# A change to a kernel

A Trainium2 kernel in raw Bass. Each change is traced through the code before it is run; then its result is given, and at the end why.

## The inputs

From the reference program:

~~~python
kernel_name = 'mk_lm_tower_d1_tok_ids1024_r4_bd6b4f'
~~~

The reference program's inputs, by name, type and shape:

~~~text
x: int32 [64, 128]
L0_tok_tw0: float32 [64, 256]
L0_tok_tw1: float32 [448, 256]
L0_tok_tw2: float32 [3584, 256]
L0_tok_tw3: float32 [46161, 256]
L0_tok_ts0: float32 [1, 256]
L0_tok_ts1: float32 [1, 256]
L0_tok_ts2: float32 [1, 256]
L0_tok_ts3: float32 [1, 256]
L0_attn_norm1_w: float32 [256]
L0_attn_in_proj_w: float32 [1064, 256]
L0_attn_conv_w: float32 [544, 1, 4]
L0_attn_conv_b: float32 [544]
L0_attn_A_param: float32 [8, 16]
L0_attn_dt_bias: float32 [8]
L0_attn_D_skip: float32 [8]
L0_attn_out_proj_w: float32 [256, 512]
L0_attn_out_proj_b: float32 [256]
L0_attn_norm2_w: float32 [256]
L0_attn_fc1_w: float32 [1024, 256]
L0_attn_fc1_b: float32 [1024]
L0_attn_fc2_w: float32 [256, 1024]
L0_attn_fc2_b: float32 [256]
L0_ffn_weight_int8: int8 [256, 256]
L0_ffn_weight_scale: float32 [256, 1]
L0_ffn_bias: float32 [256]
~~~

## The kernel

This version passes the check below. Parts that the changes do not touch are left out, as marked.

~~~python
from contextlib import ExitStack
import concourse.bass as bass
from concourse import mybir
from concourse.alu_op_type import AluOpType as ALU
ACT = mybir.ActivationFunctionType
AX = mybir.AxisListType
F32 = mybir.dt.float32
BF16 = mybir.dt.bfloat16
I32 = mybir.dt.int32
I8 = mybir.dt.int8
P = 128
SEQS, LEN, D = 64, 128, 256
KD = D // P
G = 4
GROUPS = SEQS // G
TOK = G * LEN
DIN, NST, HEADS, HP = 512, 16, 8, 64
UT = DIN // P
FF = 4 * D
FT = FF // P
SMALL = 2 * NST
TAPS = 4
HG = 2
CH = 2
CL = LEN // CH
SC = G * CH
LANES = HG * SC
# ... lines 28 to 48 left out
        self.sem, self.per = sem, per
    def at(self, g, k=None):
        return g * self.per + (self.per if k is None else k)
def build(nc, a, out):
    with ExitStack() as ctx:
        def sb(name, shape, dt=F32):
            return ctx.enter_context(nc.sbuf_tensor(name, shape, dt))
        def sem(name):
            return ctx.enter_context(nc.semaphore(name))
# ... lines 58 to 60 left out
        w_in = sb("w_in", [P, KD, 2 * DIN + 2 * SMALL])
# ... lines 62 to 84 left out
        def c(name, i=0, rows=slice(0, P)):
            return cols[rows, where[name][0] + i:where[name][0] + i + 1]
# ... lines 87 to 89 left out
        bank = [ctx.enter_context(nc.psum_tensor(f"bank{i}", [P, 512], F32)) for i in range(8)]
        tb, sbk, pj = bank[0:2], bank[2:4], bank[4:8]
# ... lines 92 to 119 left out
        with ExitStack() as part:
            def tmp(name, shape, dt=F32):
                return part.enter_context(nc.sbuf_tensor(name, shape, dt))
# ... lines 123 to 158 left out
            def _(sp):
                sp.dma_start(ids[:], a["ids_t"]).then_inc(ids_in, 16)
                sp.dma_start(ts4[:], a["ts"]).then_inc(const_in, 16)
                sp.dma_start(tsb[:], a["ts_rows"]).then_inc(const_in, 16)
                sp.dma_start(cols[:], a["cols"]).then_inc(const_in, 16)
                sp.dma_start(ident[:], a["ident"]).then_inc(const_in, 16)
                for n, (src, np_, nr, _) in enumerate(tiles):
                    if n >= RING:
                        sp.wait_ge(tile_read, n - RING + 1)
                    sp.dma_start(ring[n % RING][0:np_, 0:nr, :], src).then_inc(rows_in[n % RING], 16)
                for dst, name in LATE:
                    sp.dma_start(dst[:], a[name]).then_inc(w_late, 16)
# ... lines 171 to 181 left out
            def _(act):
                for dst, name in WEIGHTS:
                    act.dma_start(dst[:], a[name]).then_inc(weight_in, 16)
# ... lines 185 to 193 left out
                for q in range(QUADS):
# ... lines 195 to 198 left out
                    act.activation(hot4[:, q % 2, :], bank[2 + q % 2][0:4, :], ACT.Copy).then_inc(hot_rows, 1)
# ... lines 200 to 238 left out
            def _(dve):
# ... lines 240 to 261 left out
                dve.tensor_scalar(cn("omega"), small[:, 2:4], 0.5, None, ALU.mult)
                dve.tensor_scalar(cn("neg_omega"), small[:, 2:4], -0.5, None, ALU.mult)
# ... lines 264 to 323 left out
                for i in (1, 2, 3):
                    for dst, s in ((0, small[:, 12 + i:13 + i]), (1, small[:, 8 + i:9 + i])):
                        first = hot[:, :, 0] if i == 1 else tok[:, dst, :]
                        last = dve.scalar_tensor_tensor(tok[:, dst, :], hot[:, :, i], s, first, ALU.mult, ALU.add)
# ... lines 328 to 330 left out
        LEAD = 3
        stage = ctx.enter_context(ExitStack())
        def sb(name, shape, dt=F32):
            return stage.enter_context(nc.sbuf_tensor(name, shape, dt))
        xr = sb("xr", [P, G, D])
        xT = sb("xT", [P, KD, TOK])
# ... lines 337 to 341 left out
        bc = sb("bc", [P, LEN])
        bsq = sb("bsq", [P, LEN])
        nrm = sb("nrm", [P, LEN])
        bcd = sb("bcd", [P, LEN])
        dt = sb("dt", [P, LEN])
        soft = sb("soft", [P, LEN])
        dd = sb("dd", [P, LEN])
        X2 = sb("X2", [P, CL, 2, LANES])
# ... lines 350 to 352 left out
        d_rep = sb("d_rep", [P, HG, TOK])
# ... lines 354 to 356 left out
        ends = sb("ends", [P, 4, SC])
        rm_end = sb("rm_end", [P, SC])
        Kf = sb("Kf", [P, HG * G, 3 * CL])
        Qf = sb("Qf", [P, HG, TOK])
        MT = [sb(f"MT{i}", [P, G, LEN]) for i in range(4)]
        uT = sb("uT", [P, UT, TOK])
        utok = sb("utok", [P, G, DIN])
        sq = utok[:].rearrange("p j f -> p (j f)")
        sz = sb("sz", [P, UT, TOK])
        gl = [sb(f"gl{i}", [P, TOK]) for i in range(LEAD)]
# ... lines 367 to 372 left out
        st3 = sb("st3", [P, G, 6])
        mv3 = sb("mv3", [P, G, 2])
        mx3 = sb("mx3", [P, G])
        mn3 = sb("mn3", [P, G])
# ... lines 377 to 382 stand in the diff
        ln = signal("ln", 5)
        xr_ready = signal("xr_ready", G)
        xr_T = signal("xr_T", KD)
        xT_ready = signal("xT_ready", KD)
# ... lines 387 to 389 left out
        cv = signal("cv", TAPS - 1)
# ... lines 391 to 396 left out
        d_ready = signal("d_ready", 1)
# ... lines 398 to 400 left out
        d_in = signal("d_in", 16 * 4 * HG)
        b_in = signal("b_in", 16 * 2 * 4)
        c_in = signal("c_in", 16 * 2 * 4)
        x_ready = signal("x_ready", 4)
        bk_ready = signal("bk_ready", HG)
# ... lines 406 to 409 left out
        inverted = signal("inverted", HG)
        k_ready = signal("k_ready", 3)
        q_ready = signal("q_ready", HG)
        u_mm = signal("u_mm", UT)
        u_tap0 = signal("u_tap0", UT)
        u_cv = signal("u_cv", UT * (TAPS - 1))
        u_ready = signal("u_ready", UT)
        z_mm = signal("z_mm", UT)
        z_left = signal("z_left", 1)
        z_ready = signal("z_ready", UT)
# ... lines 420 to 422 left out
        s_mm = signal("s_mm", HG)
        m_ready = signal("m_ready", HG * 4)
        y_mm = signal("y_mm", HG * 2)
        gate1 = signal("gate1", UT)
        yg_ready = signal("yg_ready", UT)
# ... lines 428 to 447 left out
        def since(g, n=1):
            return not isinstance(g, int) or g >= n
        def chunks(ap):
            return ap.rearrange("p (s t) -> p t s", t=CL)
# ... lines 452 to 467 left out
        def pe_out_bias(pe, dst):
            pe.matmul(dst[:, :].rearrange("p (j c) -> p j c", j=2), pick[:],
                      bias3[:].unsqueeze(1).to_broadcast([P, 2, D]), start=True, stop=False,
                      skip_group_check=True)
# ... lines 472 to 502 left out
        def act_norm_rows(act, g):
            if since(g):
                act.wait_ge(xr_T.sem, xr_T.at(g - 1))
            if since(g, 3):
                act.wait_ge(xm_T.sem, xm_T.at(g - 3))
            act.wait_ge(ln.sem, ln.at(g))
            for j in range(G):
                act.activation(xr[:, j, :], rows(g, j), ACT.Identity, bias=lnst[:, 7, j:j + 1],
                               scale=lnst[:, 6, j:j + 1]).then_inc(xr_ready.sem, 1)
        def pe_transpose_rows(pe, g):
# ... lines 513 to 515 left out
            elif since(g):
                pe.wait_ge(nrm_act.sem, nrm_act.at(0, 1))
                pe.wait_ge(d_ready.sem, d_ready.at(0))
# ... lines 519 to 522 left out
        def act_rows_T(act, g):
            for k in range(KD):
                if since(g) and k == 0:
                    act.wait_ge(z_left.sem, z_left.at(g - 1))
                elif since(g):
                    act.wait_ge(z_mm.sem, z_mm.at(g - 1))
                act.wait_ge(xr_T.sem, xr_T.at(g, k + 1))
                act.activation(xT[:, k, :], tb[k][:, :], ACT.Copy).then_inc(xT_ready.sem, 1)
        def project(pe, dst, c0, c1, done):
            for k in range(KD):
                last = pe.matmul(dst, w_in[:, k, c0:c1], xT[:, k, :], start=(k == 0), stop=(k == KD - 1))
            last.then_inc(done, 1)
# ... lines 535 to 545 left out
        def act_small_in(act, g):
            bc_in, dt_raw = tb[0][:, 0:LEN], tb[1][:, 0:LEN]
            if since(g):
                act.wait_ge(bc_ready.sem, bc_ready.at(g - 1))
            act.wait_ge(small_mm.sem, small_mm.at(g))
            act.activation(bc[:], bc_in, ACT.Identity, bias=c("bc_bias"), scale=c("bc_tap", TAPS - 1)) \
                .then_inc(tap0.sem, 1)
            act.activation(dt[:], dt_raw, ACT.Identity, bias=c("dt_bias")).then_inc(dt_in.sem, 1)
            act.activation(soft[:], dt_raw, ACT.Abs, bias=c("dt_bias")).then_inc(dt_in.sem, 1)
        def act_small_dt(act, g):
            act.preload_act_table_set("natural_log_exp_and_others")
            act.wait_ge(dt_in.sem, dt_in.at(g))
            act.activation(soft[:], soft[:], ACT.Exp, scale=-1.0).then_inc(dt_act.sem, 1)
            act.wait_ge(dt_act.sem, dt_act.at(g, 1))
            act.activation(soft[:], soft[:], ACT.Ln, bias=1.0).then_inc(dt_act.sem, 1)
        def act_small_silu(act, g):
            act.wait_ge(cv.sem, cv.at(g))
            act.activation(bc[:], bc[:], ACT.Silu).then_inc(bc_silu.sem, 1)
            act.wait_ge(bc_silu.sem, bc_silu.at(g))
            act.activation(bsq[:], bc[:], ACT.Square).then_inc(bc_sq.sem, 1)
        def act_small_norm(act, g):
            act.wait_ge(ss_mm.sem, ss_mm.at(g))
            act.activation(bsq[:], tb[1][:, LEN:2 * LEN], ACT.Identity, bias=c("eps6")).then_inc(nrm_act.sem, 1)
        def act_small_rsqrt(act, g):
            act.wait_ge(nrm_act.sem, nrm_act.at(g, 1))
            act.activation(nrm[:], bsq[:], ACT.Ln).then_inc(nrm_act.sem, 1)
            act.wait_ge(nrm_act.sem, nrm_act.at(g, 2))
            act.activation(nrm[:], nrm[:], ACT.Exp, scale=-0.5).then_inc(nrm_act.sem, 1)
        def dve_conv_small(dve, g):
            dve.wait_ge(tap0.sem, tap0.at(g))
            for i in range(1, TAPS):
                if i > 1:
                    dve.wait_ge(cv.sem, cv.at(g, i - 1))
                dve.scalar_tensor_tensor(bc[:, i:], tb[0][:, 0:LEN - i], c("bc_tap", TAPS - 1 - i), bc[:, i:],
                                         ALU.mult, ALU.add).then_inc(cv.sem, 1)
        def pe_ss(pe, g):
            pe.wait_ge(bc_sq.sem, bc_sq.at(g))
            pe.matmul(tb[1][:, LEN:2 * LEN], norm_sum[:], bsq[:], start=True, stop=True).then_inc(ss_mm.sem, 1)
        def dve_d(dve, g):
            if since(g):
                dve.wait_ge(d_stored.sem, d_stored.at(g - 1))
            dve.wait_ge(dt_act.sem, dt_act.at(g))
            dve.scalar_tensor_tensor(dd[:], dt[:], 0.0, soft[:], ALU.max, ALU.add) \
                .then_inc(d_ready.sem, 1)
        def dve_bc(dve, g):
            if since(g):
                dve.wait_ge(bc_stored.sem, bc_stored.at(g - 1))
            dve.wait_ge(nrm_act.sem, nrm_act.at(g))
            dve.scalar_tensor_tensor(bcd[:], nrm[:], -0.5, nrm[:], ALU.mult, ALU.mult).then_inc(nrm_dve.sem, 1)
            dve.wait_ge(nrm_dve.sem, nrm_dve.at(g, 1))
            dve.tensor_tensor(bcd[:], bsq[:], bcd[:], ALU.mult).then_inc(nrm_dve.sem, 1)
            dve.wait_ge(nrm_dve.sem, nrm_dve.at(g, 2))
            dve.scalar_tensor_tensor(nrm[:], bcd[:], 1.5, nrm[:], ALU.add, ALU.mult).then_inc(nrm_dve.sem, 1)
            dve.wait_ge(nrm_dve.sem, nrm_dve.at(g, 3))
            dve.tensor_tensor(bcd[:], bc[:], nrm[:], ALU.mult).then_inc(bc_ready.sem, 1)
        def sp_replicate(sp, g):
            sp.wait_ge(d_ready.sem, d_ready.at(g))
            if since(g):
                sp.wait_ge(d_in.sem, d_in.at(g - 1))
                sp.wait_ge(x_ready.sem, x_ready.at(g - 1))
            for j in range(G):
                sp.dma_start(d_rows[:, j, :], dd[SMALL * j:SMALL * j + HEADS, :]).then_inc(d_stored.sem, 16)
            sp.wait_ge(d_stored.sem, d_stored.at(g))
            for hg in range(HG):
                for head in range(4):
                    row = 4 * hg + head
                    sp.dma_start(d_rep[32 * head:32 * head + 32, hg, :],
                                 d_rows[row:row + 1, :, :].rearrange("r j t -> r (j t)").to_broadcast([32, TOK])) \
                        .then_inc(d_in.sem, 16)
            sp.wait_ge(bc_ready.sem, bc_ready.at(g))
            if since(g):
                sp.wait_ge(b_in.sem, b_in.at(g - 1))
                sp.wait_ge(c_in.sem, c_in.at(g - 1))
            for j in range(G):
                sp.dma_start(bc_rows[:, j, :], bcd[SMALL * j:SMALL * (j + 1), :]).then_inc(bc_stored.sem, 16)
            sp.wait_ge(bc_stored.sem, bc_stored.at(g))
            if since(g):
                sp.wait_ge(bk_ready.sem, bk_ready.at(g - 1))
                sp.wait_ge(kq.sem, kq.at(g - 1))
            for rep, row, arrived in ((b_rep, 0, b_in), (c_rep, NST, c_in)):
# ... lines 626 to 631 stand in the diff
                    act.wait_ge(rec.sem, rec.at(g - 1))
                    act.wait_ge(bk_ready.sem, bk_ready.at(g - 1))
                act.wait_ge(d_in.sem, d_in.at(g))
            for hg in hgs:
                for part, w in ((0, "omega"), (1, "neg_omega")):
                    act.activation(X2[:, :, part, hg * SC:(hg + 1) * SC], chunks(d_rep[:, hg, :]), ACT.Copy,
                                   scale=c(w, hg)).then_inc(x_ready.sem, 1)
        def dve_bk(dve, g, hg):
            if hg == 0:
                if since(g):
                    dve.wait_ge(k_ready.sem, k_ready.at(g - 1))
                dve.wait_ge(x_ready.sem, x_ready.at(g))
                dve.wait_ge(b_in.sem, b_in.at(g))
            s = slice(hg * SC, (hg + 1) * SC)
            dve.scalar_tensor_tensor(bk[:, :, s], X2[:, :, 0, s], c("inv_a", hg), chunks(b_rep[:]),
                                     ALU.mult, ALU.mult).then_inc(bk_ready.sem, 1)
        def pool_recurrence(pool, g, steps):
            if steps[0] == 0:
                if since(g):
# ... lines 651 to 653 left out
                pool.wait_ge(x_ready.sem, x_ready.at(g))
            for t in steps:
                if t:
                    pool.wait_ge(rec.sem, rec.at(g, 2 * t))
                pool.tensor_tensor(stp[:], Gs[:, t, ::-1, :], X2[:, t, :, :], ALU.mult).then_inc(rec.sem, 1)
                pool.wait_ge(rec.sem, rec.at(g, 2 * t + 1))
                pool.tensor_tensor(Gs[:, t + 1, :, :], Gs[:, t, :, :], stp[:], ALU.add).then_inc(rec.sem, 1)
        def dve_last_steps(dve, g):
            for t in range(POOL_STEPS, CL):
                dve.wait_ge(rec.sem, rec.at(g, 2 * t))
                dve.tensor_tensor(stp[:], Gs[:, t, ::-1, :], X2[:, t, :, :], ALU.mult).then_inc(rec.sem, 1)
                dve.wait_ge(rec.sem, rec.at(g, 2 * t + 1))
                dve.tensor_tensor(Gs[:, t + 1, :, :], Gs[:, t, :, :], stp[:], ALU.add).then_inc(rec.sem, 1)
        def dve_first_products(dve):
# ... lines 668 to 676 left out
            dve.wait_ge(x_ready.sem, x_ready.at(0))
            dve.scalar_tensor_tensor(re[2], X2[:, 0::2, 0, :], -1.0, X2[:, 1::2, 0, :], ALU.mult, ALU.mult) \
                .then_inc(pair, 1)
            dve.tensor_tensor(im[2], X2[:, 0::2, :, :], X2[:, 1::2, :, :], ALU.add).then_inc(pair, 1)
# ... lines 681 to 683 left out
            for k in (2, 4):
# ... lines 685 to 690 left out
                dve.tensor_tensor(re[2 * k], re[k][:, 0::2, :], re[k][:, 1::2, :], ALU.mult).then_inc(pair, 1)
                dve.tensor_tensor(cross, im[k][:, 0::2, 0, :], im[k][:, 1::2, 0, :], ALU.mult).then_inc(pair, 1)
                dve.wait_ge(pair, done + 2)
                dve.tensor_tensor(im[2 * k], im[2 * k], spare(1, n), ALU.add).then_inc(pair, 1)
# ... lines 695 to 700 stand in the diff
                dve.tensor_tensor(spare(0, 1), both(re[8][:, k:k + 1, :], 1), Gs[:, t:t + 1, :, :], ALU.mult) \
                    .then_inc(pair, 1)
                dve.tensor_tensor(spare(1, 1), im[8][:, k:k + 1, :, :], Gs[:, t:t + 1, ::-1, :], ALU.mult) \
# ... lines 704 to 707 left out
            for k in (4, 2):
# ... lines 709 to 711 left out
                    .then_inc(pair, 1)
                dve.tensor_tensor(spare(1, n), im[k][:, 0::2, :, :], Gs[:, 0:CL:2 * k, ::-1, :], ALU.mult) \
                    .then_inc(pair, 1)
# ... lines 715 to 720 stand in the diff
            dve.tensor_tensor(Gs[:, 1:CL:2, :, :], Gs[:, 0:CL:2, :, :], spare(0, CL // 2), ALU.add) \
                .then_inc(rec.sem, 2 * CL)
        def act_squares(act, g):
            act.wait_ge(rec.sem, rec.at(g))
            if since(g):
                act.wait_ge(y_mm.sem, y_mm.at(g - 1))
            act.activation(sq.rearrange("p (t a l) -> p t a l", t=CL, a=2), Gs[:, 1:, :, :], ACT.Square, scale=DOWN40) \
                .then_inc(sq_ready.sem, 1)
# ... lines 729 to 732 left out
        def dve_keys(dve, g):
            dve.wait_ge(rec.sem, rec.at(g))
            dve.wait_ge(bk_ready.sem, bk_ready.at(g))
            if since(g):
# ... lines 737 to 759 left out
            bcast = lambda i: ends[:, i, :].unsqueeze(2).to_broadcast([P, SC, CL])
            t1 = rm[:].rearrange("p t l -> p (t l)").rearrange("p (a s t) -> p a s t", a=2, s=SC)
# ... lines 762 to 764 left out
            for hg in range(HG):
                dve.tensor_tensor(Qf[:, hg, :].rearrange("p (s t) -> p s t", t=CL),
                                  Gs[:, 1:, 0, hg * SC:(hg + 1) * SC].rearrange("p t s -> p s t"),
# ... lines 768 to 776 left out
        def dve_inverse(dve, g, hg):
            half_rm = rm[:, :, hg * SC:(hg + 1) * SC]
            if hg == 0:
                dve.wait_ge(kq.sem, kq.at(g))
            dve.reciprocal(half_rm, half_rm).then_inc(inverted.sem, 1)
        def dve_queries(dve, g, hg):
            dve.wait_ge(inverted.sem, inverted.at(g, hg + 1))
            q = Qf[:, hg, :].rearrange("p (s t) -> p s t", t=CL)
            dve.scalar_tensor_tensor(q, rm[:, :, hg * SC:(hg + 1) * SC].rearrange("p t s -> p s t"), DOWN80, q,
                                     ALU.mult, ALU.mult).then_inc(q_ready.sem, 1)
        def pe_u(pe, g, tiles):
            for f in tiles:
                if since(g):
                    pe.wait_ge(gate1.sem, gate1.at(g - 1, f + 1))
                project(pe, pj[f][:, :], DIN + f * P, DIN + (f + 1) * P, u_mm.sem)
        def act_u_tap0(act, g, tiles=range(UT)):
            for f in tiles:
                act.wait_ge(u_mm.sem, u_mm.at(g, f + 1))
                if since(g):
                    act.wait_ge(yg_ready.sem, yg_ready.at(g - 1, f + 1))
                act.activation(uT[:, f, :], pj[f][:, :], ACT.Identity, bias=c("u_bias", f),
                               scale=c("u_tap", f * TAPS + TAPS - 1)).then_inc(u_tap0.sem, 1)
        def dve_conv_u(dve, g, tiles):
            n = tiles[0] * (TAPS - 1)
            for i in range(1, TAPS):
                for f in tiles:
                    ps = pj[f][:, :].rearrange("p (s t) -> p s t", s=G)
                    acc = uT[:, f, :].rearrange("p (s t) -> p s t", s=G)
                    if i == 1:
                        dve.wait_ge(u_tap0.sem, u_tap0.at(g, f + 1))
                    else:
                        dve.wait_ge(u_cv.sem, u_cv.at(g, n + 1 - len(tiles)))
                    dve.scalar_tensor_tensor(acc[:, :, i:], ps[:, :, 0:LEN - i],
# ... lines 810 to 828 stand in the diff
            last.then_inc(z_mm.sem, 1)
        def act_silu_z(act, g, tiles):
            if tiles[0] == 0 and since(g):
# ... lines 832 to 838 stand in the diff
                if staged is not None:
                    pe.wait_ge(nrm_act.sem, nrm_act.at(staged, 1))
                    pe.wait_ge(d_ready.sem, d_ready.at(staged))
            if j >= 2:
                pe.wait_ge(utok_ready.sem, utok_ready.at(g, j - 1))
            for f in range(UT):
                last = pe.transpose(tb[j % 2][:, f * P:(f + 1) * P], uT[:, f, j * LEN:(j + 1) * LEN], ident[:])
            last.then_inc(u_T.sem, 1)
        def act_utok(act, g):
            act.wait_ge(kq.sem, kq.at(g))
            if since(g):
                act.wait_ge(y_mm.sem, y_mm.at(g - 1))
            for j in range(G):
                act.wait_ge(u_T.sem, u_T.at(g, j + 1))
                act.activation(utok[:, j, :], tb[j % 2][:, :], ACT.Copy).then_inc(utok_ready.sem, 1)
        def act_layer_norm(act, g):
            act.wait_ge(ln.sem, ln.at(g))
            if since(g):
                act.wait_ge(seeded.sem, seeded.at(g - 1))
                act.wait_ge(xm_ready.sem, xm_ready.at(g - 1))
            for j in range(G):
                act.activation(xl[:, j, :], rows(g, j), ACT.Identity, bias=off1[:, bass.ds(g * G + j, 1)],
                               scale=rs1[:, bass.ds(g * G + j, 1)]).then_inc(xl_ready.sem, 1)
# ... lines 862 to 866 left out
        score_bank = (tb[0], tb[1], pj[2], pj[3])
        def pe_scores(pe, g, hg):
            if hg == 0:
                pe.wait_ge(k_ready.sem, k_ready.at(g))
                pe.wait_ge(utok_ready.sem, utok_ready.at(g))
                pe.wait_ge(z_ready.sem, z_ready.at(g))
                if since(g):
# ... lines 874 to 876 left out
            pe.wait_ge(q_ready.sem, q_ready.at(g, hg + 1))
            for j in range(G):
                for ch in range(CH):
                    for hh in range(4):
                        own = slice(32 * hh, 32 * hh + 32)
                        t = j * LEN + ch * CL
                        last = pe.matmul(score_bank[hh][:, t:t + CL], Kf[own, hg * G + j, ch * CL:ch * CL + P],
                                         Qf[own, hg, t:t + CL], start=True, stop=True)
            last.then_inc(s_mm.sem, 1)
        def dve_mask(dve, g, hg, hh):
            if hh == 0:
                dve.wait_ge(s_mm.sem, s_mm.at(g, hg + 1))
            if hg:
                dve.wait_ge(y_mm.sem, y_mm.at(g, hh // 2 + 1))
            elif since(g):
                dve.wait_ge(y_mm.sem, y_mm.at(g - 1))
            dve.tensor_tensor(MT[hh][:], score_bank[hh][:, :].rearrange("p (j t) -> p j t", j=G),
                              causal[:].rearrange("p c t -> p (c t)").unsqueeze(1).to_broadcast([P, G, LEN]),
                              ALU.mult).then_inc(m_ready.sem, 1)
        def pe_scan_out(pe, g, hg, pair):
            pe.wait_ge(m_ready.sem, m_ready.at(g, 4 * hg + (4 if hg and pair else 2 * pair + 2 + hg)))
# ... lines 898 to 908 left out
        def dve_gate(dve, g, tiles):
            for f in tiles:
                dve.wait_ge(gate1.sem, gate1.at(g, f + 1))
                dve.wait_ge(z_ready.sem, z_ready.at(g))
                dve.tensor_tensor(sz[:, f, :], sz[:, f, :], uT[:, f, :], ALU.mult).then_inc(yg_ready.sem, 1)
# ... lines 914 to 933 left out
        def act_sum_squares(act, g, n):
            if n == 0 and since(g):
                act.wait_ge(f2_mm.sem, f2_mm.at(g - 1))
            act.wait_ge(x2_ready.sem, x2_ready.at(g, n + 1))
            for j in (2 * n, 2 * n + 1):
                act.activation(gl[n][:, (j % 2) * D:(j % 2 + 1) * D], xl[:, j, :], ACT.Square, scale=D ** -0.5,
                               accum_out=ssq[:, 0, j:j + 1]).then_inc(ssq_ready.sem, 1)
# ... lines 941 to 945 left out
        def act_rms_rows(act, g, staged):
# ... lines 947 to 950 left out
            for j in range(G):
                act.activation(xr[:, j, :], xl[:, j, :], ACT.Copy, scale=ssq[:, 2, j:j + 1]).then_inc(xm_ready.sem, 1)
# ... lines 953 to 959 left out
        def act_mlp_T(act, g):
            for k in range(KD):
                act.wait_ge(xm_T.sem, xm_T.at(g, k + 1))
                act.activation(mT[:, k, :], sbk[k][:, :], ACT.Copy).then_inc(xmT_ready.sem, 1)
# ... lines 964 to 969 left out
        def pe_fc1(pe, g, n, scanned):
            if n == 0:
                pe.wait_ge(xmT_ready.sem, xmT_ready.at(g))
            if n < 4:
                if scanned is not None:
                    pe.wait_ge(z_ready.sem, z_ready.at(scanned, n + 1))
# ... lines 976 to 989 left out
        def pe_fc2(pe, g, n):
# ... lines 991 to 993 left out
            for j in range(G):
                last = pe.matmul(sbk[j // 2][:, (j % 2) * D:(j % 2 + 1) * D], gl[n % LEAD][:, j * LEN:(j + 1) * LEN],
                                 w_fc2[:, n, :], start=False, stop=(n == FT - 1),
                                 skip_group_check=True)
# ... lines 998 to 1029 left out
        def act_x3(act, g, staged):
            act.wait_ge(q_ready.sem, q_ready.at(staged))
            if since(g):
                act.wait_ge(mx.sem, mx.at(g - 1, 1))
            act.wait_ge(ln3.sem, ln3.at(g))
            for j in range(G):
                act.activation(tmp3[:, j, :], rows(g, j), ACT.Identity, bias=back3[:, j:j + 1],
                               scale=rs3[:, bass.ds(g * G + j, 1)]).then_inc(x3.sem, 1)
# ... lines 1038 to 1068 left out
        def pe_warm(pe, dst, n):
            for _ in range(n):
                pe.matmul(dst[:, :], ident[:], w_out[:, 0:2, :].rearrange("p f c -> p (f c)"), start=True, stop=True,
                          skip_group_check=True)
        def pe_turn(pe):
            def turn(g, first, second, third, fourth, nxt):
                p, m = g - 1, g - 2
                last = second and not first
                for f in range(UT):
# ... lines 1078 to 1080 left out
                        pe_z(pe, p, f)
                if third:
                    if not second:
                        pe_warm(pe, pj[0], 5)
# ... lines 1085 to 1092 stand in the diff
                    if last and n == FT - 2:
                        pe_u_T(pe, p, None, 0)
                        pe_u_T(pe, p, None, 1)
                    if last and n == FT:
# ... lines 1097 to 1104 left out
                        pe_scan_out(pe, p, 1, 0)
                        pe_scan_out(pe, p, 1, 1)
                    if second and first and n == FT:
                        pe_u_T(pe, p, g if first else None, 0)
# ... lines 1109 to 1115 stand in the diff
                        pe_scores(pe, p, 0)
                        if not third:
                            pe_warm(pe, sbk[0], 4)
                    if third and n >= LEAD:
# ... lines 1120 to 1132 left out
                    pe_u(pe, g, (2, 3))
                if second:
                    pe_out(pe, p, sbk if first else tb)
                if not third and fourth:
# ... lines 1137 to 1143 stand in the diff
                if third:
                    act_rms_rows(act, m, g if first else None)
                if second:
                    act_silu_z(act, p, (2,))
                if first:
                    act_rows_T(act, g)
                if third:
                    act_mlp_T(act, m)
                if second:
                    act_silu_z(act, p, (3,))
                if first:
                    act_small_in(act, g)
                if third:
                    act_seed(act, m)
                if first and third:
                    act_small_silu(act, g)
# ... lines 1160 to 1175 stand in the diff
                    if second and not first and n == FT - 1:
                        act_utok(act, p)
                    if third:
                        act_gelu(act, m, n)
                    if second and n == LEAD - 1:
                        act_squares(act, p)
                    if first and n == LEAD - 1:
                        act_rep(act, g, (0, 1))
                    if second and n == 5:
                        act_layer_norm(act, p)
                if second and first:
                    act_utok(act, p)
                if fourth and second:
                    act_x3(act, g - 3, p)
                if first and second:
                    act_u_tap0(act, g)
                if nxt:
                    act_norm_rows(act, g + 1)
                if first:
                    act_silu_u(act, g, (0, 1))
                    act_silu_u(act, g, (2,))
                if second:
                    act_sum_squares(act, p, 0)
                if first:
                    act_silu_u(act, g, (3,))
                if second:
                    act_sum_squares(act, p, 1)
            act_norm_rows(act, 0)
            turns(act, turn)
        def dve_turn(dve):
            def turn(g, first, second, third, fourth, nxt):
                p, m = g - 1, g - 2
                filling = second and not third
                if nxt and not filling:
# ... lines 1210 to 1216 stand in the diff
                if second:
                    for hg in range(HG):
                        dve_bk(dve, p, hg)
                if first and not filling:
                    dve_d(dve, g)
                if second:
                    if since(p):
# ... lines 1224 to 1227 left out
                    dve_inverse(dve, p, 1)
                    if first and third:
                        dve_queries(dve, p, 1)
# ... lines 1231 to 1240 stand in the diff
                if second:
                    for hh in range(4):
                        dve_mask(dve, p, 0, hh)
                if second and not first:
                    dve_queries(dve, p, 1)
                if nxt and filling:
                    dve_quantise(dve, g + 1)
                if first and third:
                    dve_h2(dve, m)
                if fourth and third and not second:
                    dve_max3(dve, g - 3)
                if third and not second:
                    dve_h2(dve, m)
                if second:
# ... lines 1255 to 1257 left out
                    if nxt and filling:
                        dve_row_stats(dve, g + 1)
                    dve_gate(dve, p, (0, 1))
                    if first and third:
# ... lines 1262 to 1268 left out
                if first and second:
                    dve_conv_u(dve, g, (0, 1))
                    dve_conv_u(dve, g, (2,))
                if second:
                    dve_x2(dve, p, 0, sbk if first else tb)
                if first and second:
                    dve_conv_u(dve, g, (3,))
                if second:
                    dve_x2(dve, p, 1, sbk if first else tb)
                if first and second:
                    dve_bc(dve, g)
                if filling:
# ... lines 1281 to 1283 left out
                if third:
# ... lines 1285 to 1300 left out
        def pool_turn(pool):
            def turn(g, first, second, third, fourth, nxt):
# ... lines 1303 to 1311 left out
                elif second:
                    pool_rms(pool, p)
                if third:
                    pool_rstd3(pool, m)
            pool_norm_factors(pool, 0)
            turns(pool, turn)
        with nc.Block() as block:
# ... lines 1319 to 1324 stand in the diff
                turns(sp, turn)
            @block.tensor
            def _(pe):
                pe.wait_ge(w_late, 16 * len(LATE_WEIGHTS))
                pe_warm(pe, sbk[0], 10)
# ... lines 1330 to 1333 left out
            def _(act):
                act.wait_ge(w_late, 16 * len(LATE_WEIGHTS))
                for k in range(KD):
                    act.activation(w_fc1[:, k, :], w_fc1[:, k, :], ACT.Copy, scale=c("norm2", k)).then_inc(w_scaled, 1)
# ... lines 1338 to 1347 left out
        with ExitStack() as part:
            def tmp(name, shape, dt=F32):
                return part.enter_context(nc.sbuf_tensor(name, shape, dt))
# ... lines 1351 to 1373 left out
            block = part.enter_context(nc.Block())
# ... lines 1375 to 1383 left out
            def _(sp):
                def store(g, b, i):
                    sp.wait_ge(res_ready.sem, res_ready.at(g))
                    sp.dma_start(out_v[:, bass.ds(g * G, G), :], res[b][:]).then_inc(stored[b].sem, 16)
                sp.dma_start(q_cols[:], a["q_cols"]).then_inc(q_cols_in, 16)
                twice(sp, store)
                for b in range(2):
                    sp.wait_ge(stored[b].sem, stored[b].at(GROUPS // 2 - 1))
# ... lines 1392 to 1453 left out
            def _(act):
                def centre(g, b, i):
                    if later(i):
                        act.wait_ge(rounded.sem, rounded.at(g - 2))
                    act.activation(f32q[b][:, G - 1, :], rows(g, G - 1), ACT.Identity,
                                   bias=off_q[:, bass.ds(g * G + G - 1, 1)],
                                   scale=rs_q[:, bass.ds(g * G + G - 1, 1)]).then_inc(centred.sem, 1)
                def take_T(g, b, i):
# ... lines 1462 to 1464 left out
                    act.activation(wholeT[b][:].rearrange("p k t -> p (k t)"), bank[b][:, :].bitcast(BF16),
                                   ACT.Copy).then_inc(wT_ready.sem, 1)
                def scale(g, b, i):
                    if later(i):
                        act.wait_ge(out_T.sem, out_T.at(g - 2))
                    for n in range(KD):
                        act.wait_ge(acc_mm.sem, acc_mm.at(g, n + 1))
                        act.activation(accT[b][:, n, :], bank[2 * b + 2 + n][:, :], ACT.Identity,
                                       scale=q_cols[:, 0, n:n + 1], bias=q_cols[:, 1, n:n + 1]) \
# ... lines 1474 to 1549 left out
def kernel(x, L0_tok_tw0, L0_tok_tw1, L0_tok_tw2, L0_tok_tw3, L0_tok_ts0, L0_tok_ts1, L0_tok_ts2, L0_tok_ts3,
# ... lines 1551 to 1553 left out
    import numpy as np
    import concourse.bacc as bacc
    from concourse.bass_utils import run_bass_kernel_spmd
    x = np.asarray(x)
    f = {n: np.asarray(v) for n, v in locals().items() if n.startswith("L0_")}
    def wide(w):
        return np.ascontiguousarray(w.reshape(-1, P, w.shape[1]).transpose(1, 0, 2))
    def tall(v):
        return v.reshape(-1, P).T
    def rows(v):
        return np.ascontiguousarray(np.broadcast_to(v.reshape(1, -1), (P, v.size)))
    def column(n):
        return np.zeros((P, n), np.float32)
    head, part, n = np.meshgrid(np.arange(4), np.arange(2), np.arange(NST), indexing="ij")
    head, part, n = head.ravel(), part.ravel(), n.ravel()
    A = f["L0_attn_A_param"]
    taps = f["L0_attn_conv_w"][:, 0, :]
    cols = {k: column(w) for k, w in COLUMNS}
    for hg in range(HG):
        cols["a_eff"][:, hg] = A[4 * hg + head, n]
    cols["norm1"][:] = tall(f["L0_attn_norm1_w"])
    cols["norm2"][:] = tall(f["L0_attn_norm2_w"])
    cols["bc_tap"][:] = np.tile(taps[DIN:], (G, 1))
    cols["bc_bias"][:, 0] = np.tile(f["L0_attn_conv_b"][DIN:], G)
    for j in range(G):
        cols["dt_bias"][SMALL * j:SMALL * j + HEADS, 0] = f["L0_attn_dt_bias"]
    cols["u_tap"][:] = taps[:DIN].reshape(UT, P, TAPS).transpose(1, 0, 2).reshape(P, UT * TAPS)
    cols["u_bias"][:] = tall(f["L0_attn_conv_b"][:DIN])
    cols["d_skip"][:] = tall(np.repeat(f["L0_attn_D_skip"], HP))
    cols["fc1_bias"][:] = tall(f["L0_attn_fc1_b"])
    cols["part0"][:, 0] = part == 0
    cols["part1"][:, 0] = part == 1
    cols["neg_part0"][part == 0, 0] = -1.0
# ... lines 1587 to 1592 stand in the diff
        "table": np.concatenate([f[f"L0_tok_tw{i}"] for i in range(4)]),
        "ids_t": np.ascontiguousarray(ids.T),
        "ts": ts,
        "ts_rows": np.ascontiguousarray(np.broadcast_to(ts[None, 1:], (P, 3, D))),
        "cols": np.concatenate([cols[k] for k, _ in COLUMNS], axis=1),
        "ident": np.eye(P, dtype=np.float32),
        "norm_sum": np.kron(np.eye(P // NST, dtype=np.float32), np.ones((NST, NST), np.float32)),
        "causal": (s <= t).astype(np.float32),
        "w_in": wide(np.pad(f["L0_attn_in_proj_w"].T, ((0, 0), (0, SMALL - HEADS)))),
        "w_out": wide(f["L0_attn_out_proj_w"].T),
        "w_fc1": wide(f["L0_attn_fc1_w"].T),
        "w_fc2": wide(f["L0_attn_fc2_w"].T),
# ... lines 1605 to 1610 stand in the diff
    a = {k: nc.dram_tensor(f"in_{k}", v.shape, mybir.dt.from_np(v.dtype), kind="ExternalInput").ap()
         for k, v in arrays.items()}
    out = nc.dram_tensor("out", (SEQS, LEN, D), F32, kind="ExternalOutput").ap()
    build(nc, a, out)
    r = run_bass_kernel_spmd(nc, [{f"in_{k}": v for k, v in arrays.items()}], core_ids=[0])
    return r.results[0]["out"]
~~~

## The check

Each version is built for the chip and then run in the instruction-level simulator with its race detector on. The run must end, and the outputs must be finite and agree with the reference within bounds. A version can fail by a data race, a semaphore race, a deadlock, NaN or inf, wrong values, a read of memory that it has not written, or a refusal by the build. The simulator fills memory that was never written with NaN and refuses most reads of bytes that still belong to an earlier tile. The race detector takes semaphore waits and drains, with what follows from them, as order. Queue order serves between TensorE's matmuls and transposes, except in the row-tile case below; on another engine it does not order a compute instruction's write after an earlier compute instruction's read, whatever the distance. It also counts as data races, when nothing orders them, two engines on one PSUM bank and 32-partition quadrant, reads included; two matmuls from different row tiles of one tiling mode into one bank and quadrant; and two Pool instructions in which different Q7 cores both read or both write the same 16 partitions, the cores being counted from each operand's start partition. A wait on an engine's compute instruction covers its earlier compute instructions. Most reads of SBUF or PSUM bytes last written under another tensor's name are refused, padding included.

## Change 1, to the kernel above

~~~diff
--- before.py
+++ after.py
@@ -377,6 +377,8 @@
         bc_rows = nc.dram_tensor("bc_rows", (SMALL, G, LEN), F32, kind="Internal").ap()
         d_rows = nc.dram_tensor("d_rows", (HEADS, G, LEN), F32, kind="Internal").ap()
         begun = sem("begun")
+        first_in = sem("first_in")
+        d_spread = sem("d_spread")
         bias_in, halved, pick_cleared = sem("bias_in"), sem("halved"), sem("pick_cleared")
         quant = signal("quant", 2 * G)
         bn = signal("bn", G + 3)
@@ -626,6 +628,21 @@
                 for k in range(P // NST):
                     sp.dma_start(rep[k * NST:(k + 1) * NST, :],
                                  bc_rows[row:row + NST, :, :].rearrange("r j t -> r (j t)")).then_inc(arrived.sem, 16)
+        def pe_spread_d(pe):
+            pe.wait_ge(first_in, 16 * (TAPS + 1))
+            pe.wait_ge(d_ready.sem, d_ready.at(0))
+            for hg in range(HG):
+                for j in range(G):
+                    own = slice(SMALL * j, SMALL * (j + 1))
+                    last = pe.matmul(sbk[hg][:, j * LEN:(j + 1) * LEN], gl[0][own, hg * P:(hg + 1) * P], dd[own, :],
+                                     start=True, stop=True)
+            last.then_inc(d_spread, 1)
+        def act_rep_first(act):
+            act.wait_ge(d_spread, 1)
+            for hg in range(HG):
+                for part, w in ((0, "omega"), (1, "neg_omega")):
+                    act.activation(X2[:, :, part, hg * SC:(hg + 1) * SC], chunks(sbk[hg][:, :]), ACT.Copy,
+                                   scale=c(w, hg)).then_inc(x_ready.sem, 1)
         def act_rep(act, g, hgs):
             if hgs[0] == 0:
                 if since(g):
@@ -695,6 +712,7 @@
                 dve.wait_ge(pair, done + 4)
                 dve.tensor_tensor(re[2 * k], re[2 * k], cross, ALU.subtract).then_inc(pair, 1)
                 done += 6
+            dve_bc(dve, 0)
             for t in range(0, CL, 8):
                 k = t // 8
                 dve.wait_ge(pair, done)
@@ -715,6 +733,7 @@
                 dve.wait_ge(pair, done + 2)
                 dve.tensor_tensor(Gs[:, k:CL:2 * k, :, :], spare(0, n), spare(1, n), ALU.add).then_inc(pair, 1)
                 done += 3
+            dve_conv_small(dve, 1)
             dve.wait_ge(pair, done)
             dve.tensor_tensor(spare(0, CL // 2), X2[:, 0::2, :, :], Gs[:, 0:CL:2, ::-1, :], ALU.mult).then_inc(pair, 1)
             dve.wait_ge(pair, done + 1)
@@ -810,19 +829,43 @@
                                              c("u_tap", f * TAPS + TAPS - 1 - i), acc[:, :, i:],
                                              ALU.mult, ALU.add).then_inc(u_cv.sem, 1)
                     n += 1
+        def act_u_raw(act):
+            for f in range(UT):
+                act.wait_ge(u_mm.sem, u_mm.at(0, f + 1))
+                act.activation(uT[:, f, :], pj[f][:, :], ACT.Copy).then_inc(u_tap0.sem, 1)
+        def pe_conv_u(pe):
+            for f in range(UT):
+                pe.wait_ge(u_tap0.sem, u_tap0.at(0, f + 1))
+                dst = pj[f][:, :].rearrange("p (s t) -> p s t", s=G)
+                src = uT[:, f, :].rearrange("p (s t) -> p s t", s=G)
+                for i in range(TAPS):
+                    last = pe.matmul(dst[:, :, i:], MT[TAPS - 1 - i][:, f, :], src[:, :, 0:LEN - i], start=(i == 0),
+                                     stop=(i == TAPS - 1), skip_group_check=True)
+                last.then_inc(u_cv.sem, TAPS - 1)
+        def act_silu_first(act):
+            for f in range(UT):
+                act.wait_ge(u_cv.sem, u_cv.at(0, (f + 1) * (TAPS - 1)))
+                act.activation(uT[:, f, :], pj[f][:, :], ACT.Silu, bias=c("u_bias", f)).then_inc(u_ready.sem, 1)
         def u_convolved(f):
             return (TAPS - 2) * 2 + f + 1 if f < 2 else (f + 1) * (TAPS - 1)
         def act_silu_u(act, g, tiles):
             for f in tiles:
                 act.wait_ge(u_cv.sem, u_cv.at(g, u_convolved(f)))
                 act.activation(uT[:, f, :], uT[:, f, :], ACT.Silu).then_inc(u_ready.sem, 1)
+        def z_bank(g, f):
+            return sbk[f % 2] if isinstance(g, int) and g == 0 else pj[f]
         def pe_z(pe, g, f):
-            pe.wait_ge(u_cv.sem, u_cv.at(g, u_convolved(f)))
+            if since(g):
+                pe.wait_ge(u_cv.sem, u_cv.at(g, u_convolved(f)))
+            elif f < 2:
+                pe.wait_ge(x_ready.sem, x_ready.at(0, 2 * f + 2))
+            else:
+                pe.wait_ge(z_ready.sem, z_ready.at(0, f - 1))
             if f < UT - 1:
-                project(pe, pj[f][:, :], f * P, (f + 1) * P, z_mm.sem)
+                project(pe, z_bank(g, f)[:, :], f * P, (f + 1) * P, z_mm.sem)
                 return
             for k in range(KD):
-                last = pe.matmul(pj[f][:, :], w_in[:, k, f * P:(f + 1) * P], xT[:, k, :],
+                last = pe.matmul(z_bank(g, f)[:, :], w_in[:, k, f * P:(f + 1) * P], xT[:, k, :],
                                  start=(k == 0), stop=(k == KD - 1))
                 if k == 0:
                     last.then_inc(z_left.sem, 1)
@@ -832,7 +875,7 @@
                 act.wait_ge(o_mm.sem, o_mm.at(g - 1))
             for f in tiles:
                 act.wait_ge(z_mm.sem, z_mm.at(g, f + 1))
-                act.activation(sz[:, f, :], pj[f][:, :], ACT.Silu).then_inc(z_ready.sem, 1)
+                act.activation(sz[:, f, :], z_bank(g, f)[:, :], ACT.Silu).then_inc(z_ready.sem, 1)
         def pe_u_T(pe, g, staged, j):
             if j == 0:
                 pe.wait_ge(u_ready.sem, u_ready.at(g))
@@ -1085,8 +1128,11 @@
                     pe_mlp_T(pe, m)
                 if first:
                     pe_small(pe, g)
+                if second and not third:
+                    pe_conv_u(pe)
                 if first and not second:
                     pe_u(pe, g, (0, 1))
+                    pe_spread_d(pe)
                 for n in range(FT + LEAD):
                     if third and n < FT:
                         pe_fc1(pe, m, n, p if second else None)
@@ -1109,7 +1155,7 @@
                         pe_u_T(pe, p, g if first else None, 1)
                     if second and first and n == FT + 1:
                         if not third:
-                            pe_warm(pe, sbk[0], 12)
+                            pe_warm(pe, sbk[0], 4)
                         pe_u_T(pe, p, g if first else None, 2)
                         pe_u_T(pe, p, g if first else None, 3)
                     if second and first and n == FT + 2:
@@ -1137,7 +1183,46 @@
                     pe_warm(pe, pj[0], 8)
             turns(pe, turn)
         def act_turn(act):
+            def first_turn():
+                act_rows_T(act, 0)
+                act_small_in(act, 0)
+                act_small_dt(act, 0)
+                act_small_silu(act, 0)
+                act_rep_first(act)
+                act_u_raw(act)
+                act_silu_z(act, 0, (0, 1))
+                act_small_norm(act, 0)
+                act.preload_act_table_set("natural_log_exp_and_others")
+                act_small_rsqrt(act, 0)
+                act_norm_rows(act, 1)
+            def second_turn():
+                act_rows_T(act, 1)
+                act_small_in(act, 1)
+                act_small_dt(act, 1)
+                act_silu_z(act, 0, (2, 3))
+                act_small_silu(act, 1)
+                act_small_norm(act, 1)
+                act.preload_act_table_set("natural_log_exp_and_others")
+                act_small_rsqrt(act, 1)
+                act_squares(act, 0)
+                act_rep(act, 1, (0, 1))
+                act_silu_first(act)
+                act_layer_norm(act, 0)
+                act_utok(act, 0)
+                act_u_tap0(act, 1)
+                act_norm_rows(act, 2)
+                act_silu_u(act, 1, (0, 1))
+                act_silu_u(act, 1, (2,))
+                act_sum_squares(act, 0, 0)
+                act_silu_u(act, 1, (3,))
+                act_sum_squares(act, 0, 1)
             def turn(g, first, second, third, fourth, nxt):
+                if first and not third:
+                    if second:
+                        second_turn()
+                    else:
+                        first_turn()
+                    return
                 p, m = g - 1, g - 2
                 if second:
                     act_silu_z(act, p, (0, 1))
@@ -1160,16 +1245,6 @@
                     act_small_dt(act, g)
                     act_small_norm(act, g)
                     act_small_rsqrt(act, g)
-                elif first:
-                    act_small_dt(act, g)
-                    act_small_silu(act, g)
-                    if not second:
-                        act_u_tap0(act, g, (0, 1))
-                    act_small_norm(act, g)
-                    act.preload_act_table_set("natural_log_exp_and_others")
-                    act_small_rsqrt(act, g)
-                    if not second:
-                        act_u_tap0(act, g, (2, 3))
                 if fourth and third and not second:
                     act_x3(act, g - 3, GROUPS - 1)
                 for n in range(FT):
@@ -1210,7 +1285,7 @@
                     dve_quantise(dve, g + 1)
                 if not second and nxt:
                     dve_split_bias(dve)
-                if first:
+                if first and not filling:
                     dve_conv_small(dve, g)
                 if first and filling:
                     dve_d(dve, g)
@@ -1231,10 +1306,6 @@
                 if nxt and not filling:
                     dve_row_stats(dve, g + 1)
                 if not second and nxt:
-                    dve_conv_u(dve, g, (0, 1))
-                    dve_bc(dve, g)
-                    dve_conv_u(dve, g, (2,))
-                    dve_conv_u(dve, g, (3,))
                     dve_first_products(dve)
                 if second and not (first and third) and filling:
                     dve_queries(dve, p, 1)
@@ -1319,6 +1390,9 @@
             @block.sync
             def _(sp):
                 sp.dma_start(utok[:, 0, 0:D], a["out_b"]).then_inc(bias_in, 16)
+                for i in range(TAPS):
+                    sp.dma_start(MT[i][:], a["u_diag"][:, i, :, :]).then_inc(first_in, 16)
+                sp.dma_start(gl[0][:, 0:HG * P], a["head_of"]).then_inc(first_in, 16)
                 def turn(g, first, second, third, fourth, nxt):
                     if first:
                         sp_replicate(sp, g)
@@ -1587,6 +1661,10 @@
     cols["eps6"][:] = 1e-6
     cols["inv_levels"][:, 1:4] = np.float32(1.0) / np.array(LEVELS[1:4], np.float32)
     s, t = np.arange(P)[:, None, None], np.arange(LEN).reshape(1, CH, CL)
+    diagonals = np.zeros((P, TAPS, UT, P), np.float32)
+    for i in range(TAPS):
+        for ft in range(UT):
+            np.fill_diagonal(diagonals[:, i, ft, :], taps[ft * P:(ft + 1) * P, i])
     ids = x.astype(np.int32) if x.dtype != np.int32 else x
     ts = np.concatenate([f[f"L0_tok_ts{i}"] for i in range(4)])
     arrays = {
@@ -1605,6 +1683,9 @@
         "w_q": wide(f["L0_ffn_weight_int8"].T).view(np.int32),
         "out_b": rows(f["L0_attn_out_proj_b"]),
         "fc2_b": rows(f["L0_attn_fc2_b"]),
+        "u_diag": diagonals,
+        "head_of": np.tile((np.arange(SMALL)[:, None] == 4 * (np.arange(HG * P) // P) + np.arange(HG * P) % P // 32)
+                           .astype(np.float32), (P // SMALL, 1)),
         "q_cols": np.stack([tall(f["L0_ffn_weight_scale"]), tall(f["L0_ffn_bias"])], axis=1),
     }
     nc = bacc.Bacc("TRN2", target_bir_lowering=False, num_devices=1)
~~~

### Trace

1. Hunks in order.
- New semaphores `first_in`, `d_spread`.
- `pe_spread_d`: eight matmuls into `sbk[hg]` (banks 2, 3) from `gl[0]` and `dd`. `act_rep_first` reads `sbk[hg]` into `X2`, increments `x_ready`.
- `dve_bc(dve, 0)` and `dve_conv_small(dve, 1)` move into `dve_first_products`.
- `act_u_raw` (`pj[f]` to `uT`), `pe_conv_u` (`MT`, `uT` into `pj[f]`, `u_cv` by 3), `act_silu_first`; `z_bank` sends group 0's z to `sbk[f % 2]`; `pe_z` gets new waits for g = 0; `act_silu_z` reads `z_bank`.
- `pe_turn` calls `pe_conv_u` in turn 1, `pe_spread_d` in turn 0; a warm count goes 12 to 4.
- `act_turn` gets `first_turn`, `second_turn`; the `elif first` block goes.
- `dve_turn` skips `dve_conv_small` when `filling`; `dve_conv_u` and `dve_bc` for g = 0 leave turn 0.
- SP loads `MT[0..3]` and `gl[0][:, 0:256]`; host arrays `u_diag`, `head_of`.

2. `first_in`: five DMAs of 16 each give 80, and `pe.wait_ge(first_in, 16 * (TAPS + 1))` asks 80, the full count. `u_diag[:, i]` is [128, 4, 128], equal to `MT[i]` [P, G, LEN]; `head_of` is (128, 256). `gl[0]` and `MT` are read under their own names after that wait, since `pe_conv_u` follows later on the same PE queue. `sbk[0]` was last written by `pe_warm(pe, sbk[0], 10)`, a full-array matmul on PE.

3. `pe_spread_d` by hand, SMALL = 32, LEN = 128.
- hg 0, j 0: `own` 0:32, lhsT `gl[0][0:32, 0:128]`, rhs `dd[0:32, :]`, out `sbk[0][:, 0:128]`.
- hg 0, j 1: `own` 32:64, out `sbk[0][:, 128:256]`.
- j 2: 64:96, out 256:384. j 3: 96:128, out 384:512.
- hg 1 repeats this in `sbk[1]` with `gl[0][own, 128:256]`.
K = 32, M = 128, N = 128 fp32. The Trainium skill, "TensorE: Matmul & The Clock Gate", states that the row tile follows the start partition of lhsT and rhs, and that K = 32 slices at different 32-row offsets run concurrently. So j = 0..3 are row tiles 0, 32, 64, 96 of one tiling mode. Each output spans all 128 partitions, so all four quadrants of bank 2.

4. Does anything order j = 0 against j = 1? The two `wait_ge` lines stand before the loop. Inside it there is no wait, and the only increment, `last.then_inc(d_spread, 1)`, sits on the eighth matmul. Disjoint columns do not help: the Trainium skill, "PSUM — Partial Sum Buffer", states that different row tiles may not use one bank at once, that software must synchronise them, and that a different address in the same bank and quadrant still collides. The check excludes queue order across row tiles and names this pair as a race. `pe_scores` avoids it by design: `score_bank[hh]` gives each `own` slice its own bank. Here the bank index is `hg` and the row tile index is `j`, so four row tiles share bank 2, then four share bank 3. This is a data race if the block is reached.

5. Is it reached? PE turn 0 (`first and not second`) runs `pe_small`, `pe_u(pe, 0, (0, 1))`, then `pe_spread_d`. `d_ready.at(0)` = 1 comes from `dve_d(dve, 0)`, called under `first and not filling`; it waits on `dt_act` from `act_small_dt(act, 0)`, third in `first_turn`, behind `act_rows_T` and `act_small_in`, which need only PE work issued earlier. `dve_conv_small(dve, 0)` still runs in turn 0, as `filling` is false there. The `dve_quantise` and `dve_split_bias` bodies ahead of it are left out; their calls are unchanged. No printed wait blocks the path.

6. Could the build refuse first? Start partitions 0/32/64/96 with K = 32 match the tile-position rule; operands are fp32 SBUF, outputs 128 columns in one bank. These matmuls carry no `skip_group_check`, but each is its own group with `start=True, stop=True`, and nothing accumulates. In `pe_conv_u` the output is [128, 4, 128 − i], at most 512 columns in bank 4 + f, with a moving operand of the same shape; both are free-dimension strides. `act_rep_first` reads PSUM on ScalarE with a pointer scale, a legal operand. No SBUF tensor is added. No printed line gives a refusal.

7. Values of the spread. Column c of `head_of` is 1 on row 4·(c // 128) + (c % 128) // 32, tiled per 32 rows. Output partition m of `sbk[hg]`, columns of sequence j, is `dd[32j + 4hg + m // 32]`, the same as `d_rep`. `dve_d` writes `dd[:]` on all 128 partitions; the unused rows come from zero-padded weights and meet zeros. `x_ready` gets 4, equal to its `per`. `d_in` for group 0 is still raised by `sp_replicate`, and `sp.wait_ge(d_in.sem, d_in.at(g - 1))` consumes it.

8. `pe_conv_u`. Tap i uses `MT[3 - i]`, shifted by i, matching `c("u_tap", f * TAPS + TAPS - 1 - i)`. The i = 0 matmul covers the whole bank with `start=True`; later ones add on set bits. The overwrite of `pj[f]` after ACT's read is closed by `u_tap0.at(0, f + 1)`. `u_cv` steps 3, 6, 9, 12; `act_silu_first` waits for those values, which also orders its write of `uT[:, f]` after PE's read. The total 12 equals `UT * (TAPS - 1)`. `dve_mask(0)` rewrites `MT` after `s_mm`, raised by a later PE instruction.

9. `pe_z` for g = 0. f = 0 waits `x_ready` ≥ 2 (both reads of `sbk[0]`), f = 1 waits ≥ 4; f = 2 waits `z_ready` ≥ 1, f = 3 ≥ 2, each the earlier read of the same bank. Order: `act_silu_z(act, 0, (0, 1))` in `first_turn` needs `pe_z` of PE turn 1; the transposes around it need `xr_ready` of group 1 from `act_norm_rows(act, 1)`, later in `first_turn`. The placement of `pe_transpose_rows` against f is in lines 1078 to 1080, left out. `act_rows_T` waiting on `z_left`, raised at f = 3, while `act_silu_z (2, 3)` comes after it fits: f = 3 needs only `z_ready` ≥ 2 from `first_turn`.

10. DVE moves. `dve_bc(0)` waits `nrm_act.at(0)` from `act_small_rsqrt(act, 0)`; `act_small_in(act, 1)` waits `bc_ready.at(0)`, raised before `dve_conv_small(dve, 1)` waits on `tap0.at(1)`. No cycle shows among the printed lines. The removed `dve_conv_u` waits on `u_tap0` pass to `pe_conv_u`.

11. Weighing. The row-tile conflict of step 4 holds on every schedule and lies in PE turn 0, before any group 0 z matmul, so it precedes the possible ordering cycle of step 9, which rests on unseen lines. The forecast is a data race between the j = 0 and j = 1 matmuls of `pe_spread_d` in bank 2.

Verdict before the run: it fails with a data race (chance of passing: 4 in 100).

### Result

The version failed with a data race.

~~~text
PsumBankConflict: PSUM bank conflict (core 0): PE WRITE(bank2) and the earlier PE WRITE(bank2) both use PSUM bank 2, partitions 0-31, and nothing orders them: the earlier instruction is PE instruction #169 and engine PE is only synchronized with PE instructions through #164. PSUM collision: two Tensor Engine matmuls from different row tiles (stationary operands at SBUF partitions 0 and 32, tiling mode 32x128) write the same PSUM bank quadrant (partitions 0-127 and 0-127) without ordering. The PE array runs different row tiles of one tiling mode concurrently; on trn2 this is NRT error 1004 (PSUM_COLLISION) at 4 or more fp32 columns per matmul and silently wrong sums at 1-2 columns.
Prior Instruction I-1358 :  PE Matmult wait:S[d_ready]>=1 out=[dt.float32@bank2_set:[[512, 128], [1, 128]]] in=[dt.float32@dd_set:[[128, 32], [1, 128]], dt.float32@gl0_set:[[512, 32], [1, 128]]] start_tensor_calc=True stop_tensor_calc=True tile_size=(32, 128) tile_position=(0, 0) 
Current Instruction I-1359 :  PE Matmult out=[dt.float32@bank2_set+128:[[512, 128], [1, 128]]] in=[dt.float32@dd_set+4096:[[128, 32], [1, 128]], dt.float32@gl0_set+16384:[[512, 32], [1, 128]]] start_tensor_calc=True stop_tensor_calc=True tile_size=(32, 128) tile_position=(32, 0) 
~~~

## Trying a fix

Step 4 found it. I-1358 and I-1359 are `pe_spread_d`'s hg 0 matmuls for j = 0 and j = 1, at tile positions (0, 0) and (32, 0), both in bank2. A repair needs a completed semaphore wait whenever j changes; with j outermost, three waits serve both banks.

~~~diff
--- before.py
+++ after.py
@@ -632,12 +632,14 @@
             pe.wait_ge(first_in, 16 * (TAPS + 1))
             pe.wait_ge(d_ready.sem, d_ready.at(0))
-            for hg in range(HG):
-                for j in range(G):
-                    own = slice(SMALL * j, SMALL * (j + 1))
+            for j in range(G):
+                if j:
+                    pe.wait_ge(d_spread, j)
+                own = slice(SMALL * j, SMALL * (j + 1))
+                for hg in range(HG):
                     last = pe.matmul(sbk[hg][:, j * LEN:(j + 1) * LEN], gl[0][own, hg * P:(hg + 1) * P], dd[own, :],
                                      start=True, stop=True)
-            last.then_inc(d_spread, 1)
+                last.then_inc(d_spread, 1)
         def act_rep_first(act):
-            act.wait_ge(d_spread, 1)
+            act.wait_ge(d_spread, G)
             for hg in range(HG):
                 for part, w in ((0, "omega"), (1, "neg_omega")):
~~~

Each j now starts after the hg 1 matmul of the previous j has completed, which covers its hg 0 matmul too. Matmuls sharing a j share a row tile and use different banks. The count ends at 4, and ACT waits for all 4 before it reads either bank, so PE's reads of `dd` and `gl[0]` are also done by then. The remaining risk is a fault hidden behind the first one, likely in the left-out placement of `pe_transpose_rows`. Chance of passing: 84 in 100.

The patched version passed the check.

The run confirms that the semaphore waits at each change of j order the row tiles, with every check passed; it was not run on a chip. This cures the fault and gives up the overlap of the four row tiles. "A repair needs a completed semaphore wait" is too strong: a bank per slice, as in `pe_scores`, needs none. The forecast's remaining risk guessed at left-out lines. No other printed place needs mending.

## Why change 1 failed

The rule is in the Trainium skill, "PSUM — Partial Sum Buffer": different row tiles may not use one bank at once, and software must order them. Before the change these matmuls did not exist: group 0's `X2` came from `d_rep`, filled by DMA, and the same 32-row slicing in `pe_scores` was safe through one `score_bank[hh]` per slice.

A chip would be harmed: that page reports error 1004 from 4 fp32 columns, and these matmuls write 128.

The trace in hindsight. Step 4 decided it, on the row tiles counted in step 3. One clause of step 1 is false: `dve_bc` for g = 0 does not leave turn 0, because `dve_first_products`, into which it moves, is still called there under `if not second and nxt:`; step 10 uses the right place, and the forecast does not rest on the clause.

Step 5's "need only PE work issued earlier" rested on left-out lines; the result shows the block is reached, and that the build accepts it (step 6). Step 2's last writer of `sbk[0]` and step 7's "zero-padded weights" also rested on left-out PE code. Step 9's possible cycle rested on the left-out placement of `pe_transpose_rows`; the patched version keeps `pe_z`, `first_turn` and `second_turn` unchanged and runs to the end in the simulator, so it has no such cycle there.

To carry over. When a change adds matmuls of one tiling mode whose operands are slices of fewer than 128 partitions at different start partitions, and whose outputs share a 32-partition quadrant, check that each slice has its own PSUM bank or that a semaphore wait or an explicit drain separates them; disjoint columns of one bank and queue order are not enough.
